# A change to a kernel

A Trainium2 kernel in Tile for eight cores. Each change is traced through the code before it is run; then its result is given, and at the end why.

## The inputs

From the reference program:

~~~python
kernel_name = 'mk_adj_resnorm_d2_adj_512_2768ad'
def setup_float32(seed: int = 0):
    np.random.seed(seed)
    _w = jnp.asarray
    def _rec_inputs():
        import jax
        import jax.numpy as jnp
        _gk = jax.random.key(0)
        x = -0.0003929 + 0.9999 * jax.random.normal(jax.random.fold_in(_gk, 1), (128, 128, 512), jnp.float32)
        _a = jax.random.bernoulli(jax.random.fold_in(_gk, 2), 0.0625, (128, 128, 128))
        _a = jnp.logical_or(_a, jnp.swapaxes(_a, -1, -2))
        _a = jnp.logical_or(_a, jnp.eye(128, dtype=bool))
        _af = _a.astype(jnp.float32)
        _af = _af * jax.random.uniform(jax.random.fold_in(_gk, 3), (128, 128, 128), jnp.float32, 0.05, 1)
        adj = _af
        return x, adj
    x, adj = _rec_inputs()
    def _L0_gnn_setup():
        import jax, jax.numpy as jnp
        import numpy as np
        EPS = 1e-06
        key = jax.random.key(0)
        k1, k2, k3 = jax.random.split(key, 3)
        B, N, F, O = (8, 4096, 512, 512)
        x = jax.random.normal(k1, (B, N, F), dtype=jnp.float32)
        adj = jax.random.uniform(k2, (B, N, N), dtype=jnp.float32)
        W = jax.random.normal(k3, (O, 2 * F), dtype=jnp.float32) * (1.0 / np.sqrt(2 * F))
        return {'x': x, 'adj': adj, 'W': W}
    _L0_gnn_all = _L0_gnn_setup()
    _L0_gnn_in = {k: v for k, v in _L0_gnn_all.items() if k in ('W', )}
    del _L0_gnn_all
    def _L1_gnn_setup():
        import jax, jax.numpy as jnp
        import numpy as np
        B, N, F_IN, F_HID, F_OUT = (32, 1024, 512, 512, 512)
        def _gcn_layer(x, adj, W, b):
            support = jnp.einsum('bnf,fh->bnh', x, W)
            return jnp.einsum('bnm,bmh->bnh', adj, support) + b
        key = jax.random.key(0)
        ks = jax.random.split(key, 8)
        def xavier(k, fan_in, fan_out):
            bound = float(np.sqrt(6.0 / (fan_in + fan_out)))
            return jax.random.uniform(k, (fan_in, fan_out), jnp.float32, -bound, bound)
        return {'batch_graph': jax.random.normal(ks[0], (B, N, F_IN), jnp.float32), 'adj': jax.random.uniform(ks[1], (B, N, N), jnp.float32), 'W1': xavier(ks[2], F_IN, F_HID), 'b1': jnp.zeros((F_HID,), jnp.float32), 'W2': xavier(ks[3], F_HID, F_HID), 'b2': jnp.zeros((F_HID,), jnp.float32), 'W3': xavier(ks[4], F_HID, F_OUT), 'b3': jnp.zeros((F_OUT,), jnp.float32)}
    _L1_gnn_all = _L1_gnn_setup()
    _L1_gnn_in = {k: v for k, v in _L1_gnn_all.items() if k in ('W1', 'b1', 'W2', 'b2', 'W3', 'b3', )}
    del _L1_gnn_all
    return {
        "x": x,
        "adj": adj,
        "L0_gnn_W": _L0_gnn_in["W"],
        "L1_gnn_W1": _L1_gnn_in["W1"],
        "L1_gnn_b1": _L1_gnn_in["b1"],
        "L1_gnn_W2": _L1_gnn_in["W2"],
        "L1_gnn_b2": _L1_gnn_in["b2"],
        "L1_gnn_W3": _L1_gnn_in["W3"],
        "L1_gnn_b3": _L1_gnn_in["b3"],
    }
def setup_inputs():
    return {k: jnp.asarray(v).astype(jnp.bfloat16) for k, v in setup_float32(0).items()}
~~~

## The kernel

This version passes the check below.

~~~python
import concourse.bass as bass
import concourse.tile as tile
from contextlib import ExitStack
from concourse import mybir
from concourse.masks import make_identity
from concourse.replica_groups import get_cc_xor_peer_info
BF = mybir.dt.bfloat16
F32 = mybir.dt.float32
ACTF = mybir.ActivationFunctionType
ALU = mybir.AluOpType
ET = mybir.EngineType
NB, N, F, KB = 16, 128, 512, 4
def input_shard_spec():
    return {
        "x": (("core_a", "core_b", "hbm"), None, None),
        "adj": (("core_a", "core_b", "hbm"), None, None),
    }
class Plan:
    LAT = {("P", "A"): 210, ("P", "D"): 210, ("A", "P"): 180, ("D", "P"): 180, ("A", "D"): 190, ("D", "A"): 230,
           ("D", "D"): 130, ("A", "A"): 130, ("P", "P"): 0}
    SLACK = {"P": 40, "A": 100, "D": 100}
    def __init__(self):
        self.tasks = []
    def add(self, prio, engines, emit, deps=(), bank=0, frees=0, at=0):
        t = dict(id=len(self.tasks), prio=prio, engines=engines, emit=emit, deps=[d for d in deps if d is not None],
                 bank=bank, frees=frees, at=at, done=None, eng=None)
        self.tasks.append(t)
        return t
    def run(self, banks=8):
        free = {"P": 0.0, "A": 0.0, "D": 0.0}
        avail = [0.0] * banks
        todo = list(self.tasks)
        order = []
        while todo:
            best = None
            for t in todo:
                if any(d["done"] is None for d in t["deps"]):
                    continue
                if t["bank"] and not avail:
                    continue
                cand = None
                for e, dur in t["engines"].items():
                    s = max(free[e], t["at"])
                    for d in t["deps"]:
                        s = max(s, d["done"] + self.LAT.get((d["eng"], e), 150))
                    if t["bank"]:
                        s = max(s, min(avail))
                    key = (s + dur + (250 if e == "D" and len(t["engines"]) > 1 else 0), s, e, dur)
                    if cand is None or key < cand:
                        cand = key
                if cand is None:
                    continue
                _, s, e, dur = cand
                key = (max(s, free[e] + self.SLACK[e]), t["prio"], s)
                if best is None or key < best[0]:
                    best = (key, t, e, s, dur)
            assert best is not None, "no task can start"
            _, t, e, s, dur = best
            if t["bank"]:
                avail.remove(min(avail))
            t["done"], t["eng"], t["start"] = s + dur, e, s
            free[e] = s + dur
            if t["frees"]:
                avail.append(s + dur + 180)
            todo.remove(t)
            order.append(t)
        order.sort(key=lambda t: (t["start"], t["id"]))
        return order
def kernel(tc, ins, outs):
    nc = tc.nc
    x, adj, w0 = ins["x"], ins["adj"], ins["L0_gnn_W"]
    ws = [ins["L1_gnn_W%d" % i] for i in (1, 2, 3)]
    bs = [ins["L1_gnn_b%d" % i] for i in (1, 2, 3)]
    out = outs[0]
    with ExitStack() as es:
        const = es.enter_context(tc.sbuf_pool(name="const", bufs=1))
        work = es.enter_context(tc.sbuf_pool(name="work", bufs=3))
        small = es.enter_context(tc.sbuf_pool(name="small", bufs=6))
        psum = es.enter_context(tc.psum_pool(name="psum", bufs=8))
        x_sb = const.tile([N, NB, F], BF, name="x_sb")
        adj_sb = const.tile([N, NB, N], BF, name="adj_sb")
        w0_sb = [work.tile([N, 1024], BF, name="w0_sb", tag="cat", bufs=4) for _ in range(4)]
        w_sb = [const.tile([N, KB, F], BF, name="w%d_sb" % i) for i in (1, 2, 3)]
        b_sb = const.tile([N, 2, KB], BF, name="b_sb")
        b_f = const.tile([N, 2, KB], F32, name="b_f")
        b3_row = const.tile([N, F], BF, name="b3_row")
        ident = const.tile([N, N], BF, name="ident")
        w0t = const.tile([N, 8, F], BF, name="w0t")
        rhs2 = const.tile([N, NB, 2, N], BF, name="rhs2")
        deg = const.tile([N, NB], F32, name="deg")
        epsd = const.tile([N, NB], F32, name="epsd")
        recv = const.tile([N, 7, NB, F], BF, name="recv")
        make_identity(nc, ident[:])
        def load_adj(a, b):
            nc.sync.dma_start(out=adj_sb[:, a:b, :], in_=adj[a:b].rearrange("b n m -> n b m"))
        def load_x(a, b):
            nc.sync.dma_start(out=x_sb[:, a:b, :], in_=x[a:b].rearrange("b n f -> n b f"))
        def load_w(i):
            nc.sync.dma_start(out=w_sb[i][:], in_=ws[i].rearrange("(k p) h -> p k h", p=128))
        load_adj(0, 4)
        load_x(0, 2)
        for ob in range(4):
            (nc.scalar if ob < 2 else nc.sync).dma_start(out=w0_sb[ob][:], in_=w0[ob * 128:(ob + 1) * 128, :])
        load_x(2, 4)
        load_w(0)
        for i in range(2):
            nc.sync.dma_start(out=b_sb[:, i, :], in_=bs[i].rearrange("(k p) -> p k", p=128))
        nc.sync.dma_start(out=b3_row[:], in_=bs[2][None, :].to_broadcast([N, F]))
        load_adj(4, 8)
        load_x(4, 6)
        load_w(1)
        load_w(2)
        load_adj(8, 16)
        load_x(6, 8)
        load_x(8, 12)
        load_x(12, 16)
        arrive_adj = lambda b: 2600 if b < 4 else 10500 if b < 8 else 15000
        arrive_x = lambda b: 3500 if b < 2 else 7600 if b < 4 else 11500 if b < 6 else 15800 if b < 8 else 17500 if b < 12 else 19000
        W0_AT, W_AT = 6700, [9500, 13000, 14500]
        plan = Plan()
        T = {}
        def ps(dt=F32):
            return psum.tile([N, 512 if dt == F32 else 1024], dt, name="ps", tag="ps")
        def cp(eng, o, i):
            if eng == "A":
                nc.scalar.copy(out=o, in_=i)
            else:
                nc.vector.tensor_copy(out=o, in_=i)
        CP = {"A": 478, "D": 598}
        def misc(e):
            nc.vector.tensor_copy(out=b_f[:], in_=b_sb[:])
        T["bias"] = plan.add((3, 0), {"D": 100}, misc, at=10000)
        for q in range(4):
            at = arrive_adj(4 * q)
            sl = slice(4 * q, 4 * q + 4)
            def degs(e, sl=sl):
                nc.vector.reduce_sum(out=deg[:, sl], in_=adj_sb[:, sl, :], axis=mybir.AxisListType.X)
                nc.vector.tensor_scalar(out=deg[:, sl], in0=deg[:, sl], scalar1=1e-6, scalar2=None, op0=ALU.max)
                nc.vector.tensor_tensor(out=epsd[:, sl], in0=deg[:, sl], in1=deg[:, sl], op=ALU.mult)
                nc.vector.tensor_scalar(out=epsd[:, sl], in0=epsd[:, sl], scalar1=1e-5, scalar2=None, op0=ALU.mult)
            T["deg", q] = plan.add((4 * q, 0), {"D": 1100}, degs, at=at)
            st = {}
            def padj(e, q=q, st=st):
                st["p"] = ps(BF)
                for b in range(4):
                    nc.tensor.transpose(st["p"][:, b * N:(b + 1) * N], adj_sb[:, 4 * q + b, :], ident[:])
            pt = plan.add((4 * q, 0), {"P": 264}, padj, bank=1, at=at)
            def eadj(e, q=q, st=st):
                cp(e, rhs2[:, 4 * q:4 * q + 4, 1, :], st["p"][:, :512].rearrange("p (g n) -> p g n", g=4))
            T["adjT", q] = plan.add((4 * q, 0), CP, eadj, [pt], frees=1)
        T["w0t"] = []
        for k2 in range(4):
            st = {}
            def pw(e, k2=k2, st=st):
                st["p"] = ps(BF)
                for kk in range(2):
                    for ob in range(4):
                        k = k2 * 2 + kk
                        nc.tensor.transpose(st["p"][:, kk * 512 + ob * N: kk * 512 + (ob + 1) * N],
                                            w0_sb[ob][:, k * N:(k + 1) * N], ident[:])
            pt = plan.add((0, 1, k2), {"P": 530}, pw, bank=1, at=W0_AT)
            def ew(e, k2=k2, st=st):
                cp(e, w0t[:, 2 * k2:2 * k2 + 2, :].rearrange("p a b -> p (a b)"), st["p"][:])
            T["w0t"].append(plan.add((0, 1, k2), {"A": 900, "D": 1130}, ew, [pt], frees=1))
        def layernorm(b, stage, h, dst, eps, deps, st):
            def stats(e):
                st["st"] = small.tile([N, 6], F32, name="st", tag="st%d" % stage)
                nc.vector.bn_stats(out=st["st"][:], in_=h()[:])
            def aggr(e):
                st["mv"] = small.tile([N, 2], F32, name="mv", tag="mv%d" % stage)
                nc.vector.bn_aggr(out=st["mv"][:], in_=st["st"][:])
            def addeps(e):
                st["rs"] = small.tile([N, 1], F32, name="rs", tag="rs%d" % stage)
                if eps is None:
                    nc.vector.tensor_scalar(out=st["rs"][:], in0=st["mv"][:, 1:2], scalar1=1e-5, scalar2=None, op0=ALU.add)
                else:
                    nc.vector.tensor_tensor(out=st["rs"][:], in0=st["mv"][:, 1:2], in1=eps, op=ALU.add)
            def sq(e):
                nc.scalar.sqrt(st["rs"][:], st["rs"][:])
            def rec(e):
                nc.vector.reciprocal(st["rs"][:], st["rs"][:])
            def norm(e):
                nc.vector.tensor_scalar(out=dst(), in0=h()[:], scalar1=st["mv"][:, 0:1], scalar2=st["rs"][:],
                                        op0=ALU.subtract, op1=ALU.mult)
            t = plan.add((b, stage, 0), {"D": 602}, stats, deps)
            t = plan.add((b, stage, 1), {"D": 75}, aggr, [t])
            t = plan.add((b, stage, 2), {"D": 70}, addeps, [t])
            t = plan.add((b, stage, 3), {"A": 95}, sq, [t])
            t = plan.add((b, stage, 4), {"D": 81}, rec, [t])
            return plan.add((b, stage, 5), {"D": 322}, norm, [t])
        for b in range(NB):
            st = {}
            q = b // 4
            def dep(name, back):
                return T.get((name, b - back))
            def dg(e, b=b):
                nc.vector.tensor_scalar(out=rhs2[:, b, 0, :], in0=ident[:], scalar1=deg[:, b:b + 1], scalar2=None, op0=ALU.mult)
            T["dg", b] = plan.add((b, 1), {"D": 163}, dg, [T["deg", q]])
            ecat = []
            for half in range(2):
                def pcat(e, b=b, half=half, st=st):
                    if half == 0:
                        st["cat"] = work.tile([N, KB, 2, N], BF, name="cat", tag="cat", bufs=4)
                    st["pc", half] = ps()
                    for z in range(2):
                        fb = half * 2 + z
                        nc.tensor.matmul(st["pc", half][:, z * 256:(z + 1) * 256], lhsT=x_sb[:, b, fb * N:(fb + 1) * N],
                                         rhs=rhs2[:, b, :, :], start=True, stop=True)
                pt = plan.add((b, 1), {"P": 262}, pcat, [T["dg", b], T["adjT", q], dep("l0", 4)], bank=1, at=arrive_x(b))
                def ecat_(e, half=half, st=st):
                    cp(e, st["cat"][:, 2 * half:2 * half + 2, :, :].rearrange("p a b c -> p (a b c)"), st["pc", half][:])
                ecat.append(plan.add((b, 1), CP, ecat_, [pt], frees=1))
            def dx(e, b=b, st=st):
                st["dx"] = work.tile([N, F], BF, name="dx", tag="dx")
                nc.vector.tensor_scalar(out=st["dx"][:], in0=x_sb[:, b, :], scalar1=deg[:, b:b + 1], scalar2=None, op0=ALU.mult)
            tdx = plan.add((b, 1), {"D": 263}, dx, [T["deg", q], dep("h0", 3)], at=arrive_x(b))
            def pl0(e, st=st):
                st["pl"] = ps()
                for fb in range(KB):
                    for kind in range(2):
                        nc.tensor.matmul(st["pl"][:], lhsT=st["cat"][:, fb, kind, :], rhs=w0t[:, kind * 4 + fb, :],
                                         start=(kind == 0 and fb == 0), stop=(kind == 1 and fb == 3))
            T["l0", b] = plan.add((b, 2), {"P": 2104}, pl0, ecat + T["w0t"], bank=1)
            def h0(e, st=st):
                st["h"] = work.tile([N, F], BF, name="h", tag="h", bufs=4)
                nc.vector.scalar_tensor_tensor(out=st["h"][:], in0=st["pl"][:], scalar=0.0, in1=st["dx"][:], op0=ALU.max, op1=ALU.add)
            T["h0", b] = plan.add((b, 2), {"D": 602}, h0, [T["l0", b], tdx, dep("n0", 4)], frees=1)
            def x1dst(st=st):
                st["x1"] = work.tile([N, F], BF, name="x1", tag="x1")
                return st["x1"][:]
            T["n0", b] = layernorm(b, 3, lambda st=st: st["h"], x1dst, epsd[:, b:b + 1], [T["h0", b], dep("a1", 3)], st)
            def x1b(e, st=st):
                st["x1b"] = work.tile([N, F], BF, name="x1b", tag="x1b", bufs=4)
                nc.vector.tensor_tensor(out=st["x1b"][:], in0=st["x1"][:], in1=b3_row[:], op=ALU.add)
            tx1b = plan.add((b + 1, 3), {"D": 335}, x1b, [T["n0", b], dep("h3", 4)])
            def pa1(e, b=b, st=st):
                st["pa"] = ps()
                for fb in range(KB):
                    nc.tensor.matmul(st["pa"][:, fb * N:(fb + 1) * N], lhsT=st["x1"][:, fb * N:(fb + 1) * N], rhs=rhs2[:, b, 1, :],
                                     start=True, stop=True)
            T["a1", b] = plan.add((b, 4), {"P": 264}, pa1, [T["n0", b]], bank=1)
            def ea1(e, st=st):
                st["aT"] = work.tile([N, KB, N], BF, name="aT", tag="aT")
                cp(e, st["aT"][:].rearrange("p k n -> p (k n)"), st["pa"][:])
            ta = plan.add((b, 4), CP, ea1, [T["a1", b], dep("h1", 3)], frees=1)
            def ph1(e, st=st):
                st["ph"] = ps()
                for hb in range(KB):
                    for fb in range(KB):
                        nc.tensor.matmul(st["ph"][:, hb * N:(hb + 1) * N], lhsT=w_sb[0][:, fb, hb * N:(hb + 1) * N], rhs=st["aT"][:, fb, :],
                                         start=(fb == 0), stop=(fb == 3))
            T["h1", b] = plan.add((b, 5), {"P": 1056}, ph1, [ta], bank=1, at=W_AT[0])
            def relu(e, key, layer, src, st=st):
                st[key] = work.tile([N, KB, N], BF, name=key, tag=key)
                for hb in range(KB):
                    if e == "A":
                        nc.scalar.activation(out=st[key][:, hb, :], in_=st[src][:, hb * N:(hb + 1) * N], func=ACTF.Relu,
                                             bias=b_f[:, layer, hb:hb + 1])
                    else:
                        nc.vector.tensor_scalar(out=st[key][:, hb, :], in0=st[src][:, hb * N:(hb + 1) * N],
                                                scalar1=b_f[:, layer, hb:hb + 1], scalar2=0.0, op0=ALU.add, op1=ALU.max)
            RELU = {"A": 640, "D": 1040}
            th = plan.add((b, 5), RELU, lambda e, r=relu: r(e, "hT", 0, "ph"), [T["h1", b], T["bias"], dep("s2", 3)], frees=1)
            def ps2(e, st=st):
                st["p2"] = ps()
                for fb in range(KB):
                    nc.tensor.matmul(st["p2"][:], lhsT=st["hT"][:, fb, :], rhs=w_sb[1][:, fb, :], start=(fb == 0), stop=(fb == 3))
            T["s2", b] = plan.add((b, 6), {"P": 1052}, ps2, [th], bank=1, at=W_AT[1])
            def es2(e, st=st):
                st["s2"] = work.tile([N, F], BF, name="s2", tag="s2")
                cp(e, st["s2"][:], st["p2"][:])
            t2 = plan.add((b, 6), CP, es2, [T["s2", b], dep("h2", 3)], frees=1)
            def ph2(e, b=b, st=st):
                st["pg"] = ps()
                for hb in range(KB):
                    nc.tensor.matmul(st["pg"][:, hb * N:(hb + 1) * N], lhsT=st["s2"][:, hb * N:(hb + 1) * N], rhs=rhs2[:, b, 1, :],
                                     start=True, stop=True)
            T["h2", b] = plan.add((b, 7), {"P": 264}, ph2, [t2], bank=1)
            tg = plan.add((b, 7), RELU, lambda e, r=relu: r(e, "h2T", 1, "pg"), [T["h2", b], dep("s3", 3)], frees=1)
            def ps3(e, st=st):
                st["p3"] = ps()
                for fb in range(KB):
                    nc.tensor.matmul(st["p3"][:], lhsT=st["h2T"][:, fb, :], rhs=w_sb[2][:, fb, :], start=(fb == 0), stop=(fb == 3))
            T["s3", b] = plan.add((b, 8), {"P": 1052}, ps3, [tg], bank=1, at=W_AT[2])
            def es3(e, st=st):
                st["s3"] = work.tile([N, F], BF, name="s3", tag="s3")
                cp(e, st["s3"][:], st["p3"][:])
            t3 = plan.add((b, 8), CP, es3, [T["s3", b], dep("z3", 3)], frees=1)
            def pz3(e, b=b, st=st):
                st["pz"] = ps()
                nc.tensor.matmul(st["pz"][:], lhsT=rhs2[:, b, 1, :], rhs=st["s3"][:], start=True, stop=True)
            T["z3", b] = plan.add((b, 9), {"P": 263}, pz3, [t3], bank=1)
            def h3(e, st=st):
                st["h3"] = work.tile([N, F], BF, name="h3", tag="h3", bufs=4)
                nc.vector.tensor_tensor(out=st["h3"][:], in0=st["pz"][:], in1=st["x1b"][:], op=ALU.add)
            T["h3", b] = plan.add((b, 9), {"D": 602}, h3, [T["z3", b], tx1b, dep("n3", 4)], frees=1)
            st3 = {}
            T["n3", b] = layernorm(b, 10, lambda st=st: st["h3"], lambda b=b: x_sb[:, b, :], None, [T["h3", b]], st3)
        order = plan.run()
        with tc.manual_schedule(engines={ET.PE, ET.Activation, ET.DVE}):
            for t in order:
                t["emit"](t["eng"])
        ov = out.rearrange("(r b) n f -> r b n f", r=8)
        total = sum(bin(get_cc_xor_peer_info(r, r).peer_dma_mask).count("1") for r in range(1, 8))
        with tc.collective(replica_groups=[list(range(8))], shared_outs=[recv[:]], sems=NB) as cc:
            for arm in tc.SwitchCoreId([ET.Pool, ET.SP], n=128):
                rank = arm.logical % 8
                if rank:
                    info = get_cc_xor_peer_info(arm.logical, rank)
                    for b in range(NB):
                        cc.remote_dma(recv[:, rank - 1, b, :], x_sb[:, b, :], remote_sem=cc.sems[b],
                                      pid=info.peer_pid, routing_id=info.peer_routing_id, dma_engine_mask=info.peer_dma_mask)
                else:
                    cc.wait_entry_barrier(synchronizes=[])
                    for b in range(NB):
                        nc.sync.dma_start(out=ov[0, b], in_=x_sb[:, b, :])
                        cc.wait_inc(cc.sems[b], total, acquire=[recv[:, :, b, :]])
                        nc.sync.dma_start(out=ov[1:8, b].rearrange("r n f -> n r f"), in_=recv[:, :, b, :])
        if False:
            for t in order:
                print(t["start"], t["eng"], t["prio"])
~~~

## The check

Each version is built for the chip and then run in the instruction-level simulator with its race detector on. The run must end, and the outputs must be finite and agree with the reference within bounds. A version can fail by a data race, a semaphore race, a deadlock, NaN or inf, wrong values, a read of memory that it has not written, or a refusal by the build. The simulator fills memory that was never written with NaN and refuses most reads of bytes that still belong to an earlier tile. Tile gives a tile its slot at its first write; tiles of one tag take their slots in the order in which the code first writes them, while other ready work may be reordered; a deadlock over slots is found when the kernel is built.

## Change 1, to the kernel above

~~~diff
--- before.py
+++ after.py
@@ -17,8 +17,9 @@
     }
 class Plan:
     LAT = {("P", "A"): 210, ("P", "D"): 210, ("A", "P"): 180, ("D", "P"): 180, ("A", "D"): 190, ("D", "A"): 230,
-           ("D", "D"): 130, ("A", "A"): 130, ("P", "P"): 0}
-    SLACK = {"P": 40, "A": 100, "D": 100}
+           ("D", "D"): 130, ("A", "A"): 130, ("P", "P"): 0, ("D", "G"): 250, ("G", "D"): 250}
+    BIAS = 250
+    SLACK = {"P": 40, "A": 100, "D": 100, "G": 100}
     def __init__(self):
         self.tasks = []
     def add(self, prio, engines, emit, deps=(), bank=0, frees=0, at=0):
@@ -27,7 +28,7 @@
         self.tasks.append(t)
         return t
     def run(self, banks=8):
-        free = {"P": 0.0, "A": 0.0, "D": 0.0}
+        free = {"P": 0.0, "A": 0.0, "D": 0.0, "G": 0.0}
         avail = [0.0] * banks
         todo = list(self.tasks)
         order = []
@@ -45,7 +46,7 @@
                         s = max(s, d["done"] + self.LAT.get((d["eng"], e), 150))
                     if t["bank"]:
                         s = max(s, min(avail))
-                    key = (s + dur + (250 if e == "D" and len(t["engines"]) > 1 else 0), s, e, dur)
+                    key = (s + dur + (self.BIAS if e == "D" and len(t["engines"]) > 1 else 0), s, e, dur)
                     if cand is None or key < cand:
                         cand = key
                 if cand is None:
@@ -64,6 +65,7 @@
                 avail.append(s + dur + 180)
             todo.remove(t)
             order.append(t)
+        self.end = max(t["done"] for t in order)
         order.sort(key=lambda t: (t["start"], t["id"]))
         return order
 def kernel(tc, ins, outs):
@@ -78,45 +80,78 @@
         small = es.enter_context(tc.sbuf_pool(name="small", bufs=6))
         psum = es.enter_context(tc.psum_pool(name="psum", bufs=8))
         x_sb = const.tile([N, NB, F], BF, name="x_sb")
-        adj_sb = const.tile([N, NB, N], BF, name="adj_sb")
-        w0_sb = [work.tile([N, 1024], BF, name="w0_sb", tag="cat", bufs=4) for _ in range(4)]
+        w0_sb = [[work.tile([N, F], BF, name="w0_sb", tag=tag, bufs=4) for tag in ("h", "h3")] for _ in range(4)]
         w_sb = [const.tile([N, KB, F], BF, name="w%d_sb" % i) for i in (1, 2, 3)]
         b_sb = const.tile([N, 2, KB], BF, name="b_sb")
         b_f = const.tile([N, 2, KB], F32, name="b_f")
         b3_row = const.tile([N, F], BF, name="b3_row")
         ident = const.tile([N, N], BF, name="ident")
+        fold = const.tile([N, 4, 32], F32, name="fold")
+        eps = const.tile([N, 1], F32, name="eps")
         w0t = const.tile([N, 8, F], BF, name="w0t")
-        rhs2 = const.tile([N, NB, 2, N], BF, name="rhs2")
-        deg = const.tile([N, NB], F32, name="deg")
-        epsd = const.tile([N, NB], F32, name="epsd")
+        adjT = const.tile([N, NB, N], BF, name="adjT")
+        adjnT = const.tile([N, NB, N], BF, name="adjnT")
         recv = const.tile([N, 7, NB, F], BF, name="recv")
         make_identity(nc, ident[:])
-        def load_adj(a, b):
-            nc.sync.dma_start(out=adj_sb[:, a:b, :], in_=adj[a:b].rearrange("b n m -> n b m"))
+        nc.vector.memset(eps[:], 1e-5)
+        clock = [1900.0]
+        at = {}
+        aps, xps = {}, {}
+        def arrive(cost, key):
+            clock[0] += max(cost, 370)
+            at[key] = clock[0] + 900
+        def load_adj(q):
+            aps[q] = work.tile([N, 4, 4, 32], BF, name="ap", tag="ap", bufs=2)
+            for c in range(4):
+                nc.sync.dma_start(out=aps[q][c * 32:(c + 1) * 32],
+                                  in_=adj[4 * q:4 * q + 4, :, c * 32:(c + 1) * 32].rearrange("b (u n) f -> n b u f", u=4))
+                arrive(224, ("ap", q))
+        def load_xp(b):
+            xps[b // 2] = work.tile([N, 2, 4, N], BF, name="xp", tag="xp", bufs=3)
+            for i in range(4):
+                nc.sync.dma_start(out=xps[b // 2][i * 32:(i + 1) * 32],
+                                  in_=x[b:b + 2, :, i * N:(i + 1) * N].rearrange("b (j n) f -> n b j f", j=4))
+                arrive(364, ("xp", b))
+            at["xp", b + 1] = at["xp", b]
         def load_x(a, b):
             nc.sync.dma_start(out=x_sb[:, a:b, :], in_=x[a:b].rearrange("b n f -> n b f"))
+            for k in range(a, b):
+                arrive(395, ("x", k))
         def load_w(i):
-            nc.sync.dma_start(out=w_sb[i][:], in_=ws[i].rearrange("(k p) h -> p k h", p=128))
-        load_adj(0, 4)
-        load_x(0, 2)
-        for ob in range(4):
-            (nc.scalar if ob < 2 else nc.sync).dma_start(out=w0_sb[ob][:], in_=w0[ob * 128:(ob + 1) * 128, :])
+            nc.sync.dma_start(out=w_sb[i][:], in_=ws[i].rearrange("(k p) h -> p k h", p=N))
+            arrive(1580, ("w", i))
+        for i in range(2):
+            nc.gpsimd.dma_start(out=b_sb[:, i, :], in_=bs[i].rearrange("(k p) -> p k", p=N))
+        nc.gpsimd.dma_start(out=b3_row[:], in_=bs[2][None, :].to_broadcast([N, F]))
+        load_adj(0)
+        for half in range(2):
+            for ob in range(4):
+                nc.scalar.dma_start(out=w0_sb[ob][half][:], in_=w0[ob * N:(ob + 1) * N, half * F:(half + 1) * F])
+                arrive(380, ("w0", half))
+            if half == 0:
+                load_xp(0)
+                load_x(0, 1)
+        load_x(1, 2)
+        load_xp(2)
         load_x(2, 4)
         load_w(0)
-        for i in range(2):
-            nc.sync.dma_start(out=b_sb[:, i, :], in_=bs[i].rearrange("(k p) -> p k", p=128))
-        nc.sync.dma_start(out=b3_row[:], in_=bs[2][None, :].to_broadcast([N, F]))
-        load_adj(4, 8)
+        load_adj(1)
+        load_xp(4)
         load_x(4, 6)
         load_w(1)
         load_w(2)
-        load_adj(8, 16)
+        load_xp(6)
         load_x(6, 8)
-        load_x(8, 12)
-        load_x(12, 16)
-        arrive_adj = lambda b: 2600 if b < 4 else 10500 if b < 8 else 15000
-        arrive_x = lambda b: 3500 if b < 2 else 7600 if b < 4 else 11500 if b < 6 else 15800 if b < 8 else 17500 if b < 12 else 19000
-        W0_AT, W_AT = 6700, [9500, 13000, 14500]
+        load_adj(2)
+        load_xp(8)
+        load_x(8, 10)
+        load_xp(10)
+        load_x(10, 12)
+        load_adj(3)
+        load_xp(12)
+        load_x(12, 14)
+        load_xp(14)
+        load_x(14, 16)
         plan = Plan()
         T = {}
         def ps(dt=F32):
@@ -127,118 +162,148 @@
             else:
                 nc.vector.tensor_copy(out=o, in_=i)
         CP = {"A": 478, "D": 598}
+        X = mybir.AxisListType.X
         def misc(e):
             nc.vector.tensor_copy(out=b_f[:], in_=b_sb[:])
-        T["bias"] = plan.add((3, 0), {"D": 100}, misc, at=10000)
+        T["bias"] = plan.add((3, 0), {"D": 100}, misc, at=8000)
+        def mkfold(e):
+            nc.vector.reduce_sum(out=fold[:, 0, :], in_=ident[:].rearrange("p (q c) -> p c q", q=4), axis=X)
+            for c in range(1, 4):
+                nc.vector.tensor_copy(out=fold[:, c, :], in_=fold[:, 0, :])
+        T["fold"] = plan.add((0, 0), {"D": 500}, mkfold, at=1700)
         for q in range(4):
-            at = arrive_adj(4 * q)
-            sl = slice(4 * q, 4 * q + 4)
-            def degs(e, sl=sl):
-                nc.vector.reduce_sum(out=deg[:, sl], in_=adj_sb[:, sl, :], axis=mybir.AxisListType.X)
-                nc.vector.tensor_scalar(out=deg[:, sl], in0=deg[:, sl], scalar1=1e-6, scalar2=None, op0=ALU.max)
-                nc.vector.tensor_tensor(out=epsd[:, sl], in0=deg[:, sl], in1=deg[:, sl], op=ALU.mult)
-                nc.vector.tensor_scalar(out=epsd[:, sl], in0=epsd[:, sl], scalar1=1e-5, scalar2=None, op0=ALU.mult)
-            T["deg", q] = plan.add((4 * q, 0), {"D": 1100}, degs, at=at)
             st = {}
-            def padj(e, q=q, st=st):
-                st["p"] = ps(BF)
-                for b in range(4):
-                    nc.tensor.transpose(st["p"][:, b * N:(b + 1) * N], adj_sb[:, 4 * q + b, :], ident[:])
-            pt = plan.add((4 * q, 0), {"P": 264}, padj, bank=1, at=at)
-            def eadj(e, q=q, st=st):
-                cp(e, rhs2[:, 4 * q:4 * q + 4, 1, :], st["p"][:, :512].rearrange("p (g n) -> p g n", g=4))
-            T["adjT", q] = plan.add((4 * q, 0), CP, eadj, [pt], frees=1)
-        T["w0t"] = []
+            def adjt(e, q=q):
+                nc.vector.transpose(out=adjT[:, 4 * q:4 * q + 4, :].rearrange("p b n -> p (b n)"),
+                                    in_=aps[q][:].rearrange("p b u f -> p (b u f)"))
+            def part(e, q=q, st=st):
+                st["pd"] = small.tile([N, 16], F32, name="pd", tag="pd")
+                nc.vector.reduce_sum(out=st["pd"][:], in_=aps[q][:].rearrange("p b u f -> p (b u) f"), axis=X)
+            def degp(e, st=st):
+                st["p"] = ps()
+                nc.tensor.matmul(st["p"][:, :16], lhsT=fold[:].rearrange("p a b -> p (a b)"), rhs=st["pd"][:], start=True, stop=True)
+            def clampd(e, st=st):
+                st["rp"] = small.tile([N, 16], F32, name="rp", tag="rp")
+                nc.vector.tensor_scalar(out=st["rp"][:], in0=st["p"][:, :16], scalar1=1e-6, scalar2=None, op0=ALU.max)
+            def recd(e, st=st):
+                nc.vector.reciprocal(st["rp"][:], st["rp"][:])
+            def scale(e, q=q, st=st):
+                st["apn"] = work.tile([N, 16, 32], BF, name="apn", tag="apn", bufs=2)
+                eng = nc.gpsimd if e == "G" else nc.vector
+                eng.tensor_tensor(out=st["apn"][:], in0=aps[q][:].rearrange("p b u f -> p (b u) f"),
+                                  in1=st["rp"][:, :, None].to_broadcast([N, 16, 32]), op=ALU.mult)
+            def adjnt(e, q=q, st=st):
+                nc.vector.transpose(out=adjnT[:, 4 * q:4 * q + 4, :].rearrange("p b n -> p (b n)"),
+                                    in_=st["apn"][:].rearrange("p u f -> p (u f)"))
+            pr = (4 * q - (1 if q else 0), -1)
+            t = plan.add(pr, {"D": 602}, part, at=at["ap", q])
+            t = plan.add(pr, {"P": 300}, degp, [t, T["fold"]], bank=1)
+            t = plan.add(pr, {"D": 80}, clampd, [t], frees=1)
+            t = plan.add(pr, {"D": 80}, recd, [t])
+            t = plan.add(pr, {"G": 1105} if q else {"D": 602}, scale, [t])
+            T["adjnT", q] = plan.add(pr, {"D": 602}, adjnt, [t])
+            T["adjT", q] = plan.add((4 * q, 2), {"D": 602}, adjt, at=at["ap", q])
+        T["w0t"] = {}
+        w0p = {}
+        T["w0p"] = []
+        for ob in range(4):
+            def perm(e, ob=ob):
+                w0p[ob] = work.tile([N, F], BF, name="w0p", tag="x1b", bufs=4)
+                cp(e, w0p[ob][:].rearrange("p (c i f) -> p c i f", c=4, i=4), w0_sb[ob][0][:].rearrange("p (i c f) -> p c i f", i=4, c=4))
+            T["w0p"].append(plan.add((0, 1, -1), {"D": 263, "A": 530}, perm, at=at["w0", 0]))
         for k2 in range(4):
             st = {}
             def pw(e, k2=k2, st=st):
                 st["p"] = ps(BF)
                 for kk in range(2):
+                    k = k2 * 2 + kk
                     for ob in range(4):
-                        k = k2 * 2 + kk
-                        nc.tensor.transpose(st["p"][:, kk * 512 + ob * N: kk * 512 + (ob + 1) * N],
-                                            w0_sb[ob][:, k * N:(k + 1) * N], ident[:])
-            pt = plan.add((0, 1, k2), {"P": 530}, pw, bank=1, at=W0_AT)
+                        src = (w0p[ob] if k < 4 else w0_sb[ob][1])[:, k % 4 * N:(k % 4 + 1) * N]
+                        nc.tensor.transpose(st["p"][:, kk * 512 + ob * N: kk * 512 + (ob + 1) * N], src, ident[:])
+            pt = plan.add((0, 1, k2), {"P": 700}, pw, T["w0p"] if k2 < 2 else [], bank=1, at=at["w0", k2 // 2])
             def ew(e, k2=k2, st=st):
                 cp(e, w0t[:, 2 * k2:2 * k2 + 2, :].rearrange("p a b -> p (a b)"), st["p"][:])
-            T["w0t"].append(plan.add((0, 1, k2), {"A": 900, "D": 1130}, ew, [pt], frees=1))
-        def layernorm(b, stage, h, dst, eps, deps, st):
+            T["w0t"][k2] = plan.add((0, 1, k2), {"A": 900, "D": 1130}, ew, [pt], frees=1)
+        def layernorm(b, stage, h, dst, deps, st, halves=1):
             def stats(e):
                 st["st"] = small.tile([N, 6], F32, name="st", tag="st%d" % stage)
                 nc.vector.bn_stats(out=st["st"][:], in_=h()[:])
             def aggr(e):
                 st["mv"] = small.tile([N, 2], F32, name="mv", tag="mv%d" % stage)
                 nc.vector.bn_aggr(out=st["mv"][:], in_=st["st"][:])
-            def addeps(e):
-                st["rs"] = small.tile([N, 1], F32, name="rs", tag="rs%d" % stage)
-                if eps is None:
-                    nc.vector.tensor_scalar(out=st["rs"][:], in0=st["mv"][:, 1:2], scalar1=1e-5, scalar2=None, op0=ALU.add)
+            def sq(e):
+                st["rs"] = small.tile([N, 2], F32, name="rs", tag="rs%d" % stage)
+                nc.scalar.activation(out=st["rs"][:, 0:1], in_=st["mv"][:, 1:2], func=ACTF.Sqrt, bias=eps[:])
+            def rec(e):
+                nc.vector.reciprocal(st["rs"][:, 0:1], st["rs"][:, 0:1])
+            def shift(e):
+                nc.vector.scalar_tensor_tensor(out=st["rs"][:, 1:2], in0=st["mv"][:, 0:1], scalar=-1.0, in1=st["rs"][:, 0:1],
+                                               op0=ALU.mult, op1=ALU.mult)
+            def norm(e, c):
+                w = F // halves
+                if e == "A":
+                    nc.scalar.activation(out=dst(c), in_=h()[:, c * w:(c + 1) * w], func=ACTF.Identity,
+                                         bias=st["rs"][:, 1:2], scale=st["rs"][:, 0:1])
                 else:
-                    nc.vector.tensor_tensor(out=st["rs"][:], in0=st["mv"][:, 1:2], in1=eps, op=ALU.add)
-            def sq(e):
-                nc.scalar.sqrt(st["rs"][:], st["rs"][:])
-            def rec(e):
-                nc.vector.reciprocal(st["rs"][:], st["rs"][:])
-            def norm(e):
-                nc.vector.tensor_scalar(out=dst(), in0=h()[:], scalar1=st["mv"][:, 0:1], scalar2=st["rs"][:],
-                                        op0=ALU.subtract, op1=ALU.mult)
+                    nc.vector.tensor_scalar(out=dst(c), in0=h()[:, c * w:(c + 1) * w], scalar1=st["mv"][:, 0:1],
+                                            scalar2=st["rs"][:, 0:1], op0=ALU.subtract, op1=ALU.mult)
             t = plan.add((b, stage, 0), {"D": 602}, stats, deps)
             t = plan.add((b, stage, 1), {"D": 75}, aggr, [t])
-            t = plan.add((b, stage, 2), {"D": 70}, addeps, [t])
-            t = plan.add((b, stage, 3), {"A": 95}, sq, [t])
-            t = plan.add((b, stage, 4), {"D": 81}, rec, [t])
-            return plan.add((b, stage, 5), {"D": 322}, norm, [t])
+            t = plan.add((b, stage, 2), {"A": 95}, sq, [t])
+            t = plan.add((b, stage, 3), {"D": 81}, rec, [t])
+            t2 = plan.add((b, stage, 4), {"D": 75}, shift, [t])
+            for c in range(halves):
+                tn = plan.add((b, stage, 5), {"D": 322, "A": 530} if halves == 1 else {"D": 256}, lambda e, c=c: norm(e, c), [t2])
+            return tn
+        SPLIT = {NB - 1: 2}
         for b in range(NB):
             st = {}
             q = b // 4
             def dep(name, back):
                 return T.get((name, b - back))
-            def dg(e, b=b):
-                nc.vector.tensor_scalar(out=rhs2[:, b, 0, :], in0=ident[:], scalar1=deg[:, b:b + 1], scalar2=None, op0=ALU.mult)
-            T["dg", b] = plan.add((b, 1), {"D": 163}, dg, [T["deg", q]])
-            ecat = []
-            for half in range(2):
-                def pcat(e, b=b, half=half, st=st):
-                    if half == 0:
-                        st["cat"] = work.tile([N, KB, 2, N], BF, name="cat", tag="cat", bufs=4)
-                    st["pc", half] = ps()
-                    for z in range(2):
-                        fb = half * 2 + z
-                        nc.tensor.matmul(st["pc", half][:, z * 256:(z + 1) * 256], lhsT=x_sb[:, b, fb * N:(fb + 1) * N],
-                                         rhs=rhs2[:, b, :, :], start=True, stop=True)
-                pt = plan.add((b, 1), {"P": 262}, pcat, [T["dg", b], T["adjT", q], dep("l0", 4)], bank=1, at=arrive_x(b))
-                def ecat_(e, half=half, st=st):
-                    cp(e, st["cat"][:, 2 * half:2 * half + 2, :, :].rearrange("p a b c -> p (a b c)"), st["pc", half][:])
-                ecat.append(plan.add((b, 1), CP, ecat_, [pt], frees=1))
-            def dx(e, b=b, st=st):
-                st["dx"] = work.tile([N, F], BF, name="dx", tag="dx")
-                nc.vector.tensor_scalar(out=st["dx"][:], in0=x_sb[:, b, :], scalar1=deg[:, b:b + 1], scalar2=None, op0=ALU.mult)
-            tdx = plan.add((b, 1), {"D": 263}, dx, [T["deg", q], dep("h0", 3)], at=arrive_x(b))
-            def pl0(e, st=st):
+            def xt(e, b=b, st=st):
+                st["xT"] = work.tile([N, KB, N], BF, name="xT", tag="xT", bufs=4)
+                nc.vector.transpose(out=st["xT"][:].rearrange("p c (j n) -> p c j n", j=4),
+                                    in_=xps[b // 2][:, b % 2].rearrange("p j (c f) -> p c j f", c=4))
+            txt = plan.add((b, 0), {"D": 602}, xt, [dep("l0", 4)], at=at["xp", b])
+            def pcat(e, b=b, st=st):
+                st["pc"] = ps()
+                for fb in range(KB):
+                    nc.tensor.matmul(st["pc"][:, fb * N:(fb + 1) * N], lhsT=x_sb[:, b, fb * N:(fb + 1) * N],
+                                     rhs=adjnT[:, b, :], start=True, stop=True)
+            pt = plan.add((b, 1), {"P": 262}, pcat, [T["adjnT", q]], bank=1, at=at["x", b])
+            def ecat_(e, st=st):
+                st["ag"] = work.tile([N, KB, N], BF, name="ag", tag="ag")
+                cp(e, st["ag"][:].rearrange("p a c -> p (a c)"), st["pc"][:])
+            ecat = plan.add((b, 1), CP, ecat_, [pt, dep("l0", 3)], frees=1)
+            def pl0a(e, st=st):
                 st["pl"] = ps()
                 for fb in range(KB):
-                    for kind in range(2):
-                        nc.tensor.matmul(st["pl"][:], lhsT=st["cat"][:, fb, kind, :], rhs=w0t[:, kind * 4 + fb, :],
-                                         start=(kind == 0 and fb == 0), stop=(kind == 1 and fb == 3))
-            T["l0", b] = plan.add((b, 2), {"P": 2104}, pl0, ecat + T["w0t"], bank=1)
-            def h0(e, st=st):
+                    nc.tensor.matmul(st["pl"][:], lhsT=st["xT"][:, fb, :], rhs=w0t[:, fb, :], start=(fb == 0), stop=False)
+            def pl0b(e, st=st):
+                for fb in range(KB):
+                    nc.tensor.matmul(st["pl"][:], lhsT=st["ag"][:, fb, :], rhs=w0t[:, 4 + fb, :], start=False, stop=(fb == 3))
+            tl = plan.add((b, 2), {"P": 1052}, pl0a, [txt, T["w0t"][0], T["w0t"][1]], bank=1)
+            T["l0", b] = plan.add((b, 2), {"P": 1052}, pl0b, [ecat, tl, T["w0t"][2], T["w0t"][3]])
+            def h0(e, b=b, st=st):
                 st["h"] = work.tile([N, F], BF, name="h", tag="h", bufs=4)
-                nc.vector.scalar_tensor_tensor(out=st["h"][:], in0=st["pl"][:], scalar=0.0, in1=st["dx"][:], op0=ALU.max, op1=ALU.add)
-            T["h0", b] = plan.add((b, 2), {"D": 602}, h0, [T["l0", b], tdx, dep("n0", 4)], frees=1)
-            def x1dst(st=st):
+                nc.vector.scalar_tensor_tensor(out=st["h"][:], in0=st["pl"][:], scalar=0.0, in1=x_sb[:, b, :], op0=ALU.max, op1=ALU.add)
+            T["h0", b] = plan.add((b, 2), {"D": 602}, h0, [T["l0", b], dep("n0", 4)], frees=1)
+            def x1dst(c, st=st):
                 st["x1"] = work.tile([N, F], BF, name="x1", tag="x1")
                 return st["x1"][:]
-            T["n0", b] = layernorm(b, 3, lambda st=st: st["h"], x1dst, epsd[:, b:b + 1], [T["h0", b], dep("a1", 3)], st)
+            T["n0", b] = layernorm(b, 3, lambda st=st: st["h"], x1dst, [T["h0", b], dep("a1", 3)], st)
             def x1b(e, st=st):
                 st["x1b"] = work.tile([N, F], BF, name="x1b", tag="x1b", bufs=4)
                 nc.vector.tensor_tensor(out=st["x1b"][:], in0=st["x1"][:], in1=b3_row[:], op=ALU.add)
-            tx1b = plan.add((b + 1, 3), {"D": 335}, x1b, [T["n0", b], dep("h3", 4)])
+            tx1b = plan.add((b + 1, 3), {"D": 335}, x1b, [T["n0", b], dep("h3", 4)], at=8000)
+            T["x1b", b] = tx1b
             def pa1(e, b=b, st=st):
                 st["pa"] = ps()
                 for fb in range(KB):
-                    nc.tensor.matmul(st["pa"][:, fb * N:(fb + 1) * N], lhsT=st["x1"][:, fb * N:(fb + 1) * N], rhs=rhs2[:, b, 1, :],
+                    nc.tensor.matmul(st["pa"][:, fb * N:(fb + 1) * N], lhsT=st["x1"][:, fb * N:(fb + 1) * N], rhs=adjT[:, b, :],
                                      start=True, stop=True)
-            T["a1", b] = plan.add((b, 4), {"P": 264}, pa1, [T["n0", b]], bank=1)
+            T["a1", b] = plan.add((b, 4), {"P": 264}, pa1, [T["n0", b], T["adjT", q]], bank=1)
             def ea1(e, st=st):
                 st["aT"] = work.tile([N, KB, N], BF, name="aT", tag="aT")
                 cp(e, st["aT"][:].rearrange("p k n -> p (k n)"), st["pa"][:])
@@ -249,7 +314,7 @@
                     for fb in range(KB):
                         nc.tensor.matmul(st["ph"][:, hb * N:(hb + 1) * N], lhsT=w_sb[0][:, fb, hb * N:(hb + 1) * N], rhs=st["aT"][:, fb, :],
                                          start=(fb == 0), stop=(fb == 3))
-            T["h1", b] = plan.add((b, 5), {"P": 1056}, ph1, [ta], bank=1, at=W_AT[0])
+            T["h1", b] = plan.add((b, 5), {"P": 1056}, ph1, [ta], bank=1, at=at["w", 0])
             def relu(e, key, layer, src, st=st):
                 st[key] = work.tile([N, KB, N], BF, name=key, tag=key)
                 for hb in range(KB):
@@ -265,7 +330,7 @@
                 st["p2"] = ps()
                 for fb in range(KB):
                     nc.tensor.matmul(st["p2"][:], lhsT=st["hT"][:, fb, :], rhs=w_sb[1][:, fb, :], start=(fb == 0), stop=(fb == 3))
-            T["s2", b] = plan.add((b, 6), {"P": 1052}, ps2, [th], bank=1, at=W_AT[1])
+            T["s2", b] = plan.add((b, 6), {"P": 1052}, ps2, [th], bank=1, at=at["w", 1])
             def es2(e, st=st):
                 st["s2"] = work.tile([N, F], BF, name="s2", tag="s2")
                 cp(e, st["s2"][:], st["p2"][:])
@@ -273,7 +338,7 @@
             def ph2(e, b=b, st=st):
                 st["pg"] = ps()
                 for hb in range(KB):
-                    nc.tensor.matmul(st["pg"][:, hb * N:(hb + 1) * N], lhsT=st["s2"][:, hb * N:(hb + 1) * N], rhs=rhs2[:, b, 1, :],
+                    nc.tensor.matmul(st["pg"][:, hb * N:(hb + 1) * N], lhsT=st["s2"][:, hb * N:(hb + 1) * N], rhs=adjT[:, b, :],
                                      start=True, stop=True)
             T["h2", b] = plan.add((b, 7), {"P": 264}, ph2, [t2], bank=1)
             tg = plan.add((b, 7), RELU, lambda e, r=relu: r(e, "h2T", 1, "pg"), [T["h2", b], dep("s3", 3)], frees=1)
@@ -281,41 +346,41 @@
                 st["p3"] = ps()
                 for fb in range(KB):
                     nc.tensor.matmul(st["p3"][:], lhsT=st["h2T"][:, fb, :], rhs=w_sb[2][:, fb, :], start=(fb == 0), stop=(fb == 3))
-            T["s3", b] = plan.add((b, 8), {"P": 1052}, ps3, [tg], bank=1, at=W_AT[2])
+            T["s3", b] = plan.add((b, 8), {"P": 1052}, ps3, [tg], bank=1, at=at["w", 2])
             def es3(e, st=st):
                 st["s3"] = work.tile([N, F], BF, name="s3", tag="s3")
                 cp(e, st["s3"][:], st["p3"][:])
             t3 = plan.add((b, 8), CP, es3, [T["s3", b], dep("z3", 3)], frees=1)
             def pz3(e, b=b, st=st):
                 st["pz"] = ps()
-                nc.tensor.matmul(st["pz"][:], lhsT=rhs2[:, b, 1, :], rhs=st["s3"][:], start=True, stop=True)
+                nc.tensor.matmul(st["pz"][:], lhsT=adjT[:, b, :], rhs=st["s3"][:], start=True, stop=True)
             T["z3", b] = plan.add((b, 9), {"P": 263}, pz3, [t3], bank=1)
             def h3(e, st=st):
                 st["h3"] = work.tile([N, F], BF, name="h3", tag="h3", bufs=4)
                 nc.vector.tensor_tensor(out=st["h3"][:], in0=st["pz"][:], in1=st["x1b"][:], op=ALU.add)
             T["h3", b] = plan.add((b, 9), {"D": 602}, h3, [T["z3", b], tx1b, dep("n3", 4)], frees=1)
             st3 = {}
-            T["n3", b] = layernorm(b, 10, lambda st=st: st["h3"], lambda b=b: x_sb[:, b, :], None, [T["h3", b]], st3)
+            k = SPLIT.get(b, 1)
+            T["n3", b] = layernorm(b, 10, lambda st=st: st["h3"], lambda c, b=b, w=F // k: x_sb[:, b, c * w:(c + 1) * w],
+                                   [T["h3", b]], st3, k)
         order = plan.run()
         with tc.manual_schedule(engines={ET.PE, ET.Activation, ET.DVE}):
             for t in order:
                 t["emit"](t["eng"])
         ov = out.rearrange("(r b) n f -> r b n f", r=8)
         total = sum(bin(get_cc_xor_peer_info(r, r).peer_dma_mask).count("1") for r in range(1, 8))
-        with tc.collective(replica_groups=[list(range(8))], shared_outs=[recv[:]], sems=NB) as cc:
+        pieces = [(b, slice(c * F // SPLIT.get(b, 1), (c + 1) * F // SPLIT.get(b, 1))) for b in range(NB) for c in range(SPLIT.get(b, 1))]
+        with tc.collective(replica_groups=[list(range(8))], shared_outs=[recv[:]], sems=len(pieces)) as cc:
             for arm in tc.SwitchCoreId([ET.Pool, ET.SP], n=128):
                 rank = arm.logical % 8
                 if rank:
                     info = get_cc_xor_peer_info(arm.logical, rank)
-                    for b in range(NB):
-                        cc.remote_dma(recv[:, rank - 1, b, :], x_sb[:, b, :], remote_sem=cc.sems[b],
+                    for k, (b, cols) in enumerate(pieces):
+                        cc.remote_dma(recv[:, rank - 1, b, cols], x_sb[:, b, cols], remote_sem=cc.sems[k],
                                       pid=info.peer_pid, routing_id=info.peer_routing_id, dma_engine_mask=info.peer_dma_mask)
                 else:
                     cc.wait_entry_barrier(synchronizes=[])
-                    for b in range(NB):
-                        nc.sync.dma_start(out=ov[0, b], in_=x_sb[:, b, :])
-                        cc.wait_inc(cc.sems[b], total, acquire=[recv[:, :, b, :]])
-                        nc.sync.dma_start(out=ov[1:8, b].rearrange("r n f -> n r f"), in_=recv[:, :, b, :])
-        if False:
-            for t in order:
-                print(t["start"], t["eng"], t["prio"])
+                    for k, (b, cols) in enumerate(pieces):
+                        nc.sync.dma_start(out=ov[0, b, :, cols], in_=x_sb[:, b, cols])
+                        cc.wait_inc(cc.sems[k], total, acquire=[recv[:, :, b, cols]])
+                        nc.sync.dma_start(out=ov[1:8, b, :, cols].rearrange("r n f -> n r f"), in_=recv[:, :, b, cols])
~~~

### Trace

1. The diff, hunk by hunk.
- Plan: engine "G", new LAT pairs, BIAS, `self.end`.
- Tiles: `adj_sb`, `rhs2`, `deg`, `epsd` go. `fold`, `eps`, `adjT`, `adjnT` come. W0 becomes eight [128,512] tiles in tags "h" and "h3".
- Loads: "ap" (bufs 2) and "xp" (bufs 3) in 32-partition strips; biases on the gpsimd queue.
- Per q: partial degrees, fold matmul, clamp, reciprocal, scale, two DVE transposes.
- W0: `w0p` in tag "x1b", then PE transposes.
- LayerNorm: Sqrt with a bias tile, `shift`, norm on D or A, two halves for b=15.
- Layer 0: "xT" (4), "ag" (3), one PSUM group in two tasks, residual from `x_sb`.
- Collective: 17 pieces and 17 semaphores.

2. Does the adjacency layout yield adjT? Partition c*32+n holds `adj[b, u*32+n, c*32+f]` at (b,u,f). The Trainium skill's Vector page states that the DVE transposes 32x32 blocks independently. Partition c*32+f then holds `adj[b, u*32+n, c*32+f]` at b, u*32+n, which is adjT[m, b, row] for m=c*32+f. For c=3, u=1, n=2, f=5: partition 101, column 34, value adj[b,34,101]. Correct.

3. Degrees. `pd` holds strip sums over 32 columns for each (b,u). `fold[:,0,cc]` sums `ident` over q, so it is 1 where k%32==cc, and it is copied for c=1..3. The matmul gives each m the sum of pd over k%32==m%32, thus all four strips, in fp32. `rp[:, (b u)]` is the degree of row u*32+n, which matches the `aps` element at partition c*32+n. Output is 16 columns, one bank, freed by `clampd`. The clamp at 1e-6 precedes the reciprocal, so there is no inf.

4. Does dropping deg and epsd change values? Formerly h = relu(W[deg*x, adj x]) + deg*x, with eps scaled by deg². Dividing by positive deg gives relu(W[x, adj x/deg]) + x with eps 1e-5, the same normalized result. `adjnT` carries the division and `x_sb` is the residual.

5. xT against W0's permutation. Partition i*32+n of `xp` holds x[b, j*32+n, i*128+f]. The view (c,j,f) block-transposed puts feature i*128+c*32+f on partition i*32+f of chunk c, column j*32+n. `perm` reorders (i c f) to (c i f), so after the PE transpose chunk c row i*32+f is that same feature. Chunks 4..7 come unpermuted from `w0_sb[ob][1]`, and `ag` has plain features per fb. They agree. DMA source dims b and j merge (65536 = 4*16384), as do b and u for adj (16384 = 4*4096).

6. Slots of W0. Tag "h": four W0 tiles, read by `perm`; h0 depends on l0, which depends on all `w0t`, hence on `perm`. Tag "h3": read by pw k2=2,3, before any h3. Tag "x1b": `w0p` is read by pw k2=0,1, before n0. All releases precede the reuse in plan order.

7. Can the SP loads close a cycle with the fixed DVE order? `load_adj(2)` needs aps[0] released by part, scale and adjt of q=0. Plan arrival of ap 2 is about 24100, while adjt 0 has priority (0,2) and is ready near 4300. `load_adj(3)` needs q=1's readers, priority (3,-1) and (4,2), ready near 14900, against part 3 at priority (11,-1) and near 28000 or later. `load_xp(6)` needs xt 0 and 1, which wait only for xp(0). `load_xp(10)` needs xt 4, 5, hence l0 0, 1, whose inputs are issued earlier. `load_xp(14)` needs xt 8, 9, hence l0 4, 5 and adj 1, also earlier. No cycle appears.

8. Tag "x1" has three slots, but n0[b] lists only `dep("a1", 3)`, while x1b[b-3] also reads the old tile and waits for h3[b-7]. Might DVE place n0[7] before x1b[4]? Weight 2 arrives near 20350, but s3[0] also waits for s2[0] and h2[0] behind weight 1 (near 18770), which leads to h3[0] no earlier than about 24980, and x1b[4] is ready no earlier than about 25100 at priority (5,3). x[7] arrives near 22600; pcat, copy, pl0b, h0 and statistics put n0[7] after 26000. In a middle trip PE needs about 6300 per b and favors low b, while a chain spans two or three b, so h3[b-7] is well past. The gap stays closed, by timing rather than by a dependency.

9. Other rotations: xT 4 with l0 back 4; ag 3 with l0 back 3; h 4 with n0 back 4; apn 2, scale 2 waiting for adjnt 0. The `rp` read on Pool is an ordinary tile access that gets its semaphore. Pool touches only SBUF.

10. PSUM group of layer 0: pl0a has start on fb=0 and pl0b has start=False, stop at fb=3. Matmuls between them go to other tiles, which own other banks. By the Trainium skill's PSUM page first_mm clears only its own bank, so the partial sum survives. pl0b takes no bank and h0 frees it.

11. LayerNorm: `sq` writes rs column 0 as sqrt(var+eps), `rec` inverts it, `shift` writes -mean*rstd into column 1 from column 0. On A the result is rstd*h - mean*rstd. For b=15, c=0 and c=1 write columns 0..255 and 256..511, both on DVE; x1dst runs once per b. Every column is written before it is read. `eps` is memset before use.

12. Space in bytes. Const: recv 114688, x_sb 16384, weights 12288, w0t 8192, adjT and adjnT 8192, b3_row 1024, ident 256, fold 512, and three small tiles padded to 96: 161632. Work: h, h3, x1b, xT 16384; ap 2048; xp 6144; apn 2048; seven tags of 3072 make 21504: 48128. Small: (64+64+6*32)*6 = 1920. Total 211680 against about 212,800, leaving about 1,100. It fits, narrowly.

13. Collective: pieces 0..14 are whole, 15 and 16 are the halves of b=15. Sender and receiver use the same k, so each semaphore gets one transfer from each of seven ranks, and `total` still counts the seven masks. The acquire slice equals the landed slice. Each piece of `x_sb` is read after its norm. Race-free on the printed lines.

14. Forecast: a pass. The riskiest new accesses are the strip loads reusing "ap" and "xp" ahead of their readers; the priorities and earlier-issued inputs of step 7 close them. What remains is the margin of about 1,100 bytes, the x1 rotation held by timing, and whether the DVE transpose accepts the four-dimensional view, on which the Trainium skill does not say.

Verdict before the run: it passes the check (chance of passing: 77 in 100).

### Result

The version passed the check.

## Why change 1 passed

A near version was refused by the build:

~~~text
AssertionError: matmul: the stationary operand (lhsT) lowers to [[512, 128], [128, 4], [1, 32]], which must be a [K, M] pattern with exactly one free dimension (got 3 dims including the partition dim); slice or rearrange lhsT so its free dims merge (the compiler back end: "RHS AP can only have one free dimension")
~~~

From that version to this one:

~~~diff
--- before.py
+++ after.py
@@ -205,4 +205,11 @@
             T["adjT", q] = plan.add((4 * q, 2), {"D": 602}, adjt, at=at["ap", q])
         T["w0t"] = {}
+        w0p = {}
+        T["w0p"] = []
+        for ob in range(4):
+            def perm(e, ob=ob):
+                w0p[ob] = work.tile([N, F], BF, name="w0p", tag="x1b", bufs=4)
+                cp(e, w0p[ob][:].rearrange("p (c i f) -> p c i f", c=4, i=4), w0_sb[ob][0][:].rearrange("p (i c f) -> p c i f", i=4, c=4))
+            T["w0p"].append(plan.add((0, 1, -1), {"D": 263, "A": 530}, perm, at=at["w0", 0]))
         for k2 in range(4):
             st = {}
@@ -212,8 +219,7 @@
                     k = k2 * 2 + kk
                     for ob in range(4):
-                        src = w0_sb[ob][k // 4][:]
-                        src = src.rearrange("p (i c f) -> p c i f", i=4, c=4)[:, k % 4] if k < 4 else src[:, (k - 4) * N:(k - 3) * N]
+                        src = (w0p[ob] if k < 4 else w0_sb[ob][1])[:, k % 4 * N:(k % 4 + 1) * N]
                         nc.tensor.transpose(st["p"][:, kk * 512 + ob * N: kk * 512 + (ob + 1) * N], src, ident[:])
-            pt = plan.add((0, 1, k2), {"P": 700}, pw, bank=1, at=at["w0", k2 // 2])
+            pt = plan.add((0, 1, k2), {"P": 700}, pw, T["w0p"] if k2 < 2 else [], bank=1, at=at["w0", k2 // 2])
             def ew(e, k2=k2, st=st):
                 cp(e, w0t[:, 2 * k2:2 * k2 + 2, :].rearrange("p a b -> p (a b)"), st["p"][:])
~~~

The place where the near version broke is the feature permutation of the first four W0 chunks. The strips in `xp` put feature i*128+c*32+f on partition i*32+f of chunk c, so the weight rows must be taken in (c i f) order. `perm` does that with a copy: `cp(e, w0p[ob][:].rearrange("p (c i f) -> p c i f", c=4, i=4), w0_sb[ob][0][:].rearrange("p (i c f) -> p c i f", i=4, c=4))`. After it, `src = (w0p[ob] if k < 4 else w0_sb[ob][1])[:, k % 4 * N:(k % 4 + 1) * N]` is 128 adjacent columns.

The near version gave the PE the permuted view itself: for `k < 4`, `[:, k % 4]` of the (i c f) view. That leaves four runs of 32 columns with step 128, which is the `[[512, 128], [128, 4], [1, 32]]` of the message. The transpose takes its source as the stationary operand, and by the message that operand must have exactly one free dimension. The runs do not touch, so they cannot merge. The rule comes from the message.

The copy is ordered by `T["w0p"] if k2 < 2 else []`. Its tag "x1b" has four slots for four tiles, and the first real `x1b` follows n0, hence l0, hence all of `T["w0t"]`.

On a chip. No chip run of this version is shown, and a pass in the simulator leaves that open.

The trace in hindsight. The forecast was right. Step 5 decided the values: it followed the permutation through `perm` and found the features matching. It never asked what access pattern the PE accepts as the stationary operand, the point on which the near version was refused. The arrival times of steps 7 and 8 hold: summing the `arrive` costs from 1900, with the 900 added at the end, gives 24100 for ap 2, 20350 for weight 2 and 22620 for x[7]. Step 8's later times add the plan's durations and latencies along one chain and were not read from a computed plan. Step 8 also asks only about the DVE order, although `{"D": 322, "A": 530}` lets the plan put the norm of n0 on the Scalar engine, and step 7 leaves out `load_xp(8)` and `load_xp(12)`, which wait for xt 2, 3 and xt 6, 7. The pass settles the doubts over the space margin, the x1 rotation and the four-dimensional view of the DVE transpose, for build and simulator only.

To carry over. When a layout change moves a permutation into the source of a PE transpose or an lhsT, write out the operand's steps and counts and check that its free dimensions merge into one; if not, look for a copy that makes it contiguous first.
